# A change to a kernel

A Trainium2 kernel in raw Bass. Each change is traced through the code before it is run; then its result is given, and at the end why.

## The inputs

From the reference program:

~~~python
kernel_name = 'mk_prb_d2_jaxref_r8_7768d6'
~~~

The reference program's inputs, by name, type and shape:

~~~text
L0_attn_x: float32 [8, 256, 256]
L0_attn_Wq: float32 [2048, 256]
L0_attn_Wk: float32 [2048, 256]
L0_attn_Wv: float32 [2048, 256]
L0_attn_Wb: float32 [16, 256]
L0_attn_Wo: float32 [256, 2048]
L0_attn_conv_q: float32 [2048, 4]
L0_attn_conv_k: float32 [2048, 4]
L0_attn_conv_v: float32 [2048, 4]
L0_attn_rms_w: float32 [128]
L0_ffn_router_weight: float32 [8, 256]
L0_ffn_e_score_correction_bias: float32 [8]
L0_ffn_gate_w: float32 [8, 176, 256]
L0_ffn_up_w: float32 [8, 176, 256]
L0_ffn_down_w: float32 [8, 256, 176]
L0_ffn_shared_gate_w: float32 [352, 256]
L0_ffn_shared_up_w: float32 [352, 256]
L0_ffn_shared_down_w: float32 [256, 352]
L1_attn_w0: float32 [2, 128, 128]
L1_attn_w1: float32 [2, 128, 128]
L1_attn_w2: float32 [2, 128, 128]
L1_attn_W_qkv: float32 [256, 768]
L1_attn_W_lr: float32 [256, 6]
L1_attn_b_lr: float32 [6]
L1_attn_W_proj: float32 [256, 256]
L1_attn_onorm_w: float32 [128]
L1_ffn_gate_W: float32 [6, 256]
L1_ffn_W1: float32 [6, 256, 176]
L1_ffn_b1: float32 [6, 176]
L1_ffn_W2: float32 [6, 176, 256]
L1_ffn_b2: float32 [6, 256]
~~~

## The kernel

This version passes the check below. Parts that the changes do not touch are left out, as marked.

~~~python
from collections import namedtuple
from contextlib import ExitStack
import numpy as np
import concourse.bass as bass
from concourse import mybir
F32 = mybir.dt.float32
BF16 = mybir.dt.bfloat16
U32 = mybir.dt.uint32
ALU = mybir.AluOpType
ACT = mybir.ActivationFunctionType
AX = mybir.AxisListType
P = 128
D = 256
KD = D // P
NB, S = 8, 256
T = NB * S
NT = T // P
BLK = 512
NBLK = T // BLK
TPB = BLK // P
# ... lines 21 to 24 left out
E0, F0, NG0 = 8, 176, 4
# ... lines 26 to 33 left out
H1, CH = 2, 64
NCH = S // CH
NP = NB // 2
NM = 3
NS_A, NS_B, NS_C = 3.4445, -4.775, 2.0315
BASE_LR_INV = float(np.log(np.expm1(0.01)))
# ... lines 40 to 48 stand in the diff
    level = []
    for s in LEVELS:
        low = (i // s == j // s + 1) & ((j // s) % 2 == 0)
        halves = [v.reshape(P, -1, 2, s)[:, :, n].reshape(P, P // 2) for n, v in enumerate((low, low.T))]
        level.append(np.stack(halves, 1))
    return gram, np.stack(level, 1).astype(np.uint32)
Unit = namedtuple("Unit", "n b h")
def build(nc, a, out):
    with ExitStack() as ctx:
        def sb(name, shape, dt=F32):
            return ctx.enter_context(nc.sbuf_tensor(name, shape, dt))
        def sem(name):
            return ctx.enter_context(nc.semaphore(name))
        bank = [ctx.enter_context(nc.psum_tensor(f"bank{i}", [P, 512], F32)) for i in range(8)]
        X = sb("X", [P, NT, D])
        xnT = sb("xnT", [P, KD, T])
        ident = sb("ident", [P, P])
        identb = sb("identb", [P, P], BF16)
# ... lines 67 to 70 left out
        ln_row = sb("ln_row", [P, 2, TPB, D])
        half_neg = sb("half_neg", [P, 64])
        half_pos = sb("half_pos", [P, 64])
        wbr = sb("wbr", [P, KD, NH + E0])
        bias0 = sb("bias0", [P, E0])
# ... lines 76 to 82 stand in the diff
        xsum = sb("xsum", [P, KD, NB])
        lg = sb("lg", [1, NB, E1])
        lge = sb("lge", [1, NB, E1])
        lmx = sb("lmx", [1, NB])
        lgt = sb("lgt", [1, NB, E1, E1])
# ... lines 88 to 90 left out
        lpick = sb("lpick", [1, NB, E1])
        tw = sb("tw", [1, NB, TOP1])
        tidf = sb("tidf", [1, NB, TOP1])
        tid = sb("tid", [1, NB, TOP1], mybir.dt.int32)
        s_x = sem("x_loaded")
# ... lines 96 to 104 stand in the diff
        ln_kept0, ln_kept1 = sem("ln_kept0"), sem("ln_kept1")
        rt = sem("small_steps")
        moe_w = sem("moe_weights")
        m_gate, m_up, m_cw = sem("moe_gate"), sem("moe_up"), sem("moe_cw")
        m_silu, m_h, m_prod = sem("moe_silu"), sem("moe_h"), sem("moe_prod")
        m_down, m_added = sem("moe_down"), sem("moe_added")
        s_out = sem("stored")
        ectx = ExitStack()
        def esb(name, shape, dt=F32):
            return ectx.enter_context(nc.sbuf_tensor(name, shape, dt))
# ... lines 115 to 122 left out
        cw3 = esb("cw3", [P, NT, 3, E0], BF16)
        wg = esb("wg", [P, KD, FT0 * P])
        wu = esb("wu", [P, KD, FT0 * P])
        wd = esb("wd", [P, FT0, D])
        esel = esb("esel", [3 * E0, ROUTED], BF16)
# ... lines 128 to 133 stand in the diff
            return actx.enter_context(nc.sbuf_tensor(name, shape, dt))
        NC = 2
# ... lines 136 to 201 left out
        Q_EPS = L2_EPS * RMS_EPS * HD
# ... lines 203 to 208 stand in the diff
        wn6r = tsb("wn6r", [P, NM * H1])
        w1p = tsb("w1p", [P, NP, 4, P])
        lrz = tsb("lrz", [P, NCH, NP, 6])
        lra = tsb("lra", [P, NCH, NP, 6])
# ... lines 213 to 221 stand in the diff
        vT = tsb("vT", [P, NP, 2, P])
        th = tsb("th", [P, NP, 2, P])
# ... lines 224 to 230 stand in the diff
        gtot = tsb("gtot", [P, NP, NM * 4])
# ... lines 232 to 241 left out
        onw = tsb("onw", [P, 1])
# ... lines 243 to 245 left out
        LA = tsb("LA", [P, NP, NM, 2, P])
        wlr = tsb("wlr", [P, KD, 6])
# ... lines 248 to 253 stand in the diff
        winit = flat[:, 0:2 * nw].rearrange("p (a m h d) -> p a m h d", a=2, m=NM, h=H1)
        wisq = flat[:, 2 * nw:3 * nw].rearrange("p (m h d) -> p m h d", m=NM, h=H1)
        tT, o1T, y1 = th, th, dgate
        ydram = nc.dram_tensor("attn1_rows", (NB, S, D), F32, kind="Internal").ap()
        t_const = sem("ttt_constants")
        t_exp = sem("exponentials")
        (t_xc, t_qkv, t_silu, t_nq, t_nqr, t_nqs, t_qkn, t_turn, t_turnk, t_gate, t_act, t_oms, t_f,
         t_h, t_kl, t_grad, t_gk, t_gtk, t_gsA, t_gsD, t_tot, t_gn, t_grn, t_Xs) = (sem("t_" + n) for n in (
            "xc qkv silu qk_sum qk_norm qk_inv qk_normed turned turned_kept gates gates_kept one_minus_s factor "
            "hidden k_lr grads g_kept0 g_kept1 g_sums0 g_sums1 g_total g_norm g_inverse X_scaled").split())
        (t_T, t_Tk, t_P, t_Pk, t_A, t_Ak, t_A2, t_Bm, t_BX, t_Xn, t_upd, t_wsA, t_wsD, t_wrt, t_wsc, t_wnew, t_wturn, t_wk) = (
            sem("t_" + n) for n in ("XT XT_kept X X_kept A A_kept A2 B BX X_next w_added w_sums0 w_sums1 w_root w_scale w_new "
                                    "w_turned w_kept").split())
        (t_gq, t_sq, t_t, t_tturn, t_tk, t_o, t_ok, t_osum, t_oms2, t_oinv, t_on, t_oturn, t_oTk, t_y, t_yk, t_st) = (
            sem("t_" + n) for n in ("gate_q silu_q mixed mixed_turned mixed_kept o o_kept o_sum o_mean o_inv o_normed "
                                    "o_turned oT_kept y y_kept y_stored").split())
        t_h1 = sem("t_hidden_lr")
        t_updD = sem("t_w_added_dve")
# ... lines 272 to 280 left out
        def slot(t):
            return [(kind, m, r) for m in range(NM) for n, (kind, r) in enumerate(CHAIN) if START[m] + n == t]
# ... lines 283 to 285 left out
            return bank[2 * p + LANE[m]]
# ... lines 287 to 304 stand in the diff
        pe_proj, pe_norm, pe_gram, pe_inv, pe_solve, pe_sums, pe_y = (sem(n) for n in (
            "projected", "norms_summed", "grams", "inverse_steps", "solve_steps", "O_sums", "Y"))
        act_tap0, act_silu, act_sqq, act_kx, act_gq0, act_gq1, act_gb, act_t1, act_bv, act_u, act_ot, act_osq, act_y = (sem(n) for n in (
            "tap0", "silued", "q_squared", "KX_scaled", "Gq_first_scaled", "Gq_second_scaled", "Gb_kept", "T1_kept", "bv_kept", "u0_kept", "O_kept", "O_squared", "Y_scaled"))
        dve_conv, dve_scale, dve_gk, dve_mm, dve_res, dve_w, dve_r1, dve_mean = (sem(n) for n in (
            "conv_taps", "key_scales", "Gk_kept", "MM_updated", "residual", "u_refined", "R1", "O_sums_kept"))
        pool_sq, pool_root, pool_mask, pool_b0, pool_rm, pool_osum, pool_orms, pool_x = (sem(n) for n in (
            "k_squared", "key_norms", "Gq_masked", "first_rhs", "R_minus_u", "q_squares_added", "O_inverse_rms", "Y_added"))
        block = ctx.enter_context(nc.Block())
        xcT = xnT[:].rearrange("p k (c b s) -> p k c b s", c=NCH, b=NB)
# ... lines 315 to 321 left out
        def turned_from(n, kk, g):
            if n == 0:
                return bank[2 * (g % 2) + kk][:]
            return second_bank(g, kk)[:].rearrange("p (b c s) -> p b c s", b=2, c=NCH)
        @block.sync
        def _(sp):
            sp.sem_inc(t_st, 16)
            for g in range(NBLK):
# ... lines 330 to 336 stand in the diff
            for dst, src in ((wq1[:], "wq1"), (wlr[:], "wlr"), (blr[:], "blr"), (wpj[:], "wpj"), (onw[:], "onw"), (winit, "winit")):
                sp.dma_start(dst, a[src]).then_inc(t_const, 16)
            sp.wait_ge(m_added, 2 * NBLK + 1)
            for dst, src in ((rmsw, "rmsw"), (gmask, "gmask"), (lmask, "lmask")):
                sp.dma_start(dst[:], a[src]).then_inc(a_const, 16)
            def load_identity(u):
                need(sp, pe_solve, 12 * (u.n - NBLK) + 11)
                sp.dma_start(MM[:, u.b].rearrange("p a i t -> p (a i t)"), a["eye8"]).then_inc(w_eye[u.b], 16)
            def load_head(h):
                load_identity(Unit(NBLK * h, 0, h))
                need(sp, pe_proj, 3 * NBLK * h - 1)
                sp.dma_start(hw[:, :, KEY:QRY + 1], a["hw"][bass.ds(h, 1), :, :, KEY:QRY + 1].rearrange("o p k t c -> p (o k) t c")).then_inc(w_kq, 16)
                need(sp, dve_conv, 9 * NBLK * h - 3)
                sp.dma_start(hc[:], a["hc"][bass.ds(h, 1), :, KEY:QRY + 1].rearrange("o p t c -> p (o t) c")).then_inc(w_kqtaps, 16)
                need(sp, pe_proj, 3 * NBLK * h)
                sp.dma_start(hw[:, :, VAL:], a["hw"][bass.ds(h, 1), :, :, VAL:].rearrange("o p k t c -> p (o k) t c")).then_inc(w_v, 16)
                need(sp, dve_conv, 9 * NBLK * h)
                sp.dma_start(hcv[:], a["hc"][bass.ds(h, 1), :, VAL:].rearrange("o p t c -> p (o t) c")).then_inc(w_vtaps, 16)
                for b in range(1, NBLK):
                    load_identity(Unit(NBLK * h + b, b, h))
                need(sp, pe_y, 2 * NBLK * h)
                sp.dma_start(ho[:], a["ho"][bass.ds(h, 1)].rearrange("o p n -> p (o n)")).then_inc(w_o, 16)
# ... lines 359 to 394 stand in the diff
            def ln_turn(g):
# ... lines 396 to 411 left out
            def rate_logits(p):
# ... lines 413 to 419 left out
                if p == NP - 1:
                    last.then_inc(pe_once, 1)
# ... lines 422 to 429 stand in the diff
            pe.wait_ge(ln_kept1, NBLK + 2)
            w = NH + E0
# ... lines 432 to 435 left out
            last.then_inc(pe_once, 1)
# ... lines 437 to 441 left out
            last.then_inc(pe_once, 1)
# ... lines 443 to 656 left out
            pe.wait_ge(*t_half)
# ... lines 658 to 679 left out
            def turn_qkv(c):
                for p in range(NP):
                    pe.wait_ge(t_qkn, NP * c + p + 1)
                    pe.wait_ge(t_silu, NP * (2 * c + 1) + p + 1)
                    for j in range(4):
                        last = pe.transpose(bank[2 * p][:, j * P:(j + 1) * P], qk[:, p, j, :], ident[:])
                    last.then_inc(t_turn, 1)
                for p in range(NP):
                    pe.wait_ge(t_turnk, NP * 2 * c + p + 1)
# ... lines 689 to 694 stand in the diff
                    pe.wait_ge(t_turnk, NP * (2 * c + 1) + p + 1)
                    pe.wait_ge(t_yk, NP * c + p + 1)
                    heads(A, 2 * P, lambda h: qkT[:, p, 2 + h, :], lambda i: w02[:, p, i].rearrange("p a d -> p (a d)"), p, None)
                    heads(B, P, lambda h: vT[:, p, h, :], lambda i: wT[:, 2, p, i, :], p, t_gate)
                for half, weights in enumerate(((0, 1), (2,))):
                    for p in range(NP):
# ... lines 701 to 707 left out
                        for b in range(2):
                            rows = slice(b * CH, (b + 1) * CH)
# ... lines 710 to 714 left out
                        last.then_inc(t_grad, 1)
# ... lines 716 to 727 left out
                for t in range(SLOTS):
                    for kind, m, r in slot(t):
                        for p in range(NP):
# ... lines 731 to 739 left out
                            elif kind == "A":
                                if r == 0:
                                    pe.wait_ge(t_Tk, count("T", m, 0))
# ... lines 743 to 751 left out
                            elif kind == "P":
                                pe.wait_ge(t_Xn, count("X", m, 0))
                                turn_fours(o, XgT[:, m, p], t_P)
                    for kind, m in BESIDE.get(t, ()):
                        for p in range(NP):
                            if kind == "W":
                                pe.wait_ge(t_wnew, NP * (NM * c + m) + p + 1)
                                if m == 0:
                                    pe.wait_ge(t_Xn, NP * (2 * NM * c + nth("X", 1, 1)) + p + 1)
# ... lines 761 to 774 left out
                for p in range(NP):
                    pe.wait_ge(t_tk, NP * c + p + 1)
                    pe.wait_ge(t_wk, NP * (NM * c + 2) + p + NP + 1)
# ... lines 778 to 783 stand in the diff
                        last = pe.transpose(bank[2 * p + 1][:, h * P:(h + 1) * P], on1[:, p, h, :], ident[:])
# ... lines 785 to 790 stand in the diff
                        last = pe.matmul(bank[2 * p + 1][:, 0:D], o1T[:, p, h, :], wpj[:, h, :], start=(h == 0), stop=(h == H1 - 1))
                    last.then_inc(t_y, 1)
                if nxt:
# ... lines 794 to 799 left out
            for e in range(E1):
                for kk in range(KD):
                    last = pe.matmul(bank[7][0:1, e * NB:(e + 1) * NB], gw1[:, kk, e:e + 1], xsum[:, kk, :],
                                     start=(kk == 0), stop=(kk == KD - 1))
            last.then_inc(pe_once, 1)
            pe.wait_ge(*t_plain)
            pe.wait_ge(*f_gatek)
# ... lines 807 to 855 stand in the diff
                    last = act.activation(turned_place(1, kk, g)[:, b], turned_from(1, kk, g)[:, b], ACT.Copy,
# ... lines 857 to 862 left out
            act.activation(sig0[:].rearrange("p t e -> p (t e)"), bank[2][:, 0:NT * (NH + E0)], ACT.Sigmoid).then_inc(act_once, 1)
# ... lines 864 to 867 left out
            with act.Fori(0, NBLK) as b:
                for f in range(FT0):
                    act.wait_ge(m_gate, b * FT0 + f + 1)
                    act.wait_ge(m_h, b * FT0 + f + 1)
                    act.activation(sg0[:, f % 2, :], bank[f % 2][:], ACT.Silu).then_inc(m_silu, 1)
# ... lines 873 to 877 left out
            def silu(u, t):
                act.wait_ge(dve_conv, 9 * u.n + 3 * NTH[t] + 3)
                act.activation(raw[:, u.b % 2, t, :], cv[:, t, :], ACT.Silu).then_inc(act_silu, 1)
# ... lines 881 to 985 left out
            def silu_qk(c):
                for p in range(NP):
                    act.wait_ge(t_qkv, NP * 2 * c + p + 2)
                    act.activation(qk[:, p].rearrange("p a d -> p (a d)"), bank[2 * p][:], ACT.Silu).then_inc(t_silu, 1)
            def silu_v(c):
                for p in range(NP):
                    act.wait_ge(t_qkv, NP * (2 * c + 1) + p + 2)
                    act.activation(vv[:, p].rearrange("p a d -> p (a d)"), bank[2 * p][:, 0:2 * P], ACT.Silu).then_inc(t_silu, 1)
            def keep_turned(c):
                for p in range(NP):
                    act.wait_ge(t_turn, NP * 2 * c + p + 1)
                    act.activation(qkT[:, p].rearrange("p a d -> p (a d)"), bank[2 * p][:], ACT.Copy).then_inc(t_turnk, 1)
# ... lines 998 to 1003 stand in the diff
                    gh = bank[2 * p][:].rearrange("p (h a d) -> p h a d", h=H1, a=2)
                    act.activation(hb1[:, p], gh[:, :, 1, :], ACT.Copy)
                    act.activation(th[:, p], gh[:, :, 0, :], ACT.Tanh, scale=0.5)
                    act.activation(sg1[:, p], gh[:, :, 0, :], ACT.Silu).then_inc(t_act, 1)
                    act.wait_ge(t_act, NP * c + p + 1)
                    act.activation(th[:, p], th[:, p], ACT.Copy, scale=-0.5, bias=0.5).then_inc(t_oms, 1)
                act.activation(table[:], onesP[:, 0:1], ACT.Sqrt)
                for half, weights in enumerate(((0, 1), (2,))):
                    for p in range(NP):
                        act.wait_ge(t_grad, NP * (2 * c + half) + p + 1)
# ... lines 1014 to 1026 left out
                for t in range(SLOTS):
# ... lines 1028 to 1038 left out
                    for kind, m in BESIDE.get(t, ()):
                        if kind == "N":
# ... lines 1041 to 1045 left out
                            last.then_inc(t_wsA, 1)
# ... lines 1047 to 1054 stand in the diff
                                o = bank[2 * p + (m < 2)][:].rearrange("p (i d) -> p i d", i=4)
                                act.activation(w02[:, p, :, m, :] if m < 2 else w1p[:, p], o, ACT.Copy).then_inc(t_wk, 1)
                            elif kind == "G":
                                act.wait_ge(t_gq, NP * c + p + 1)
                                gh = bank[2 * p + 1][:].rearrange("p (h a d) -> p h a d", h=H1, a=2)
                                act.activation(sg1[:, p], gh[:, :, 0, :], ACT.Silu).then_inc(t_sq, 1)
# ... lines 1061 to 1065 left out
                    if not nxt and t == GATE_SLOT:
                        act.wait_ge(t_exp, 3)
                        act.activation(lge[:], lg[:], ACT.Exp).then_inc(t_exp, 1)
                for p in range(NP):
                    act.wait_ge(t_o, NP * c + p + 1)
# ... lines 1071 to 1076 stand in the diff
                                   scale=onw[:, 0:1]).then_inc(t_oTk, 1)
                if nxt:
                    silu_v(c + 1)
                for p in range(NP):
                    act.wait_ge(t_y, NP * c + p + 1)
                    act.activation(y1[:, p].rearrange("p a d -> p (a d)"), bank[2 * p + 1][:, 0:D], ACT.Copy).then_inc(t_yk, 1)
# ... lines 1083 to 1089 left out
            act.activation(lra[:], lra[:], ACT.Exp, scale=-1.0).then_inc(t_exp, 1)
# ... lines 1091 to 1113 stand in the diff
                    dve.wait_ge(pool_x, 2 * (UNITS - NBLK + g) + 2)
                for t in tiles:
                    last = dve.bn_stats(ln_st[:, t, :], X[:, t, :])
# ... lines 1117 to 1144 left out
            def step(ins):
                nonlocal steps
                steps += 1
                ins.then_inc(rt, 1)
                dve.wait_ge(rt, steps)
# ... lines 1150 to 1180 left out
            with dve.Fori(0, NBLK) as b:
# ... lines 1182 to 1194 left out
                for i in range(2):
                    dve.wait_ge(m_down, b * 2 + i + 2)
                    xs = X[:, bass.ds(b * TPB + 2 * i, 2), :].rearrange("p t d -> p (t d)")
# ... lines 1198 to 1316 left out
            def choose_experts():
# ... lines 1318 to 1339 left out
                dve.tensor_copy(tid[:], tidf[:]).then_inc(dve_once, 1)
                step(dve.tensor_tensor(lmx[:], tw[:, :, 0], tw[:, :, 1], ALU.add))
                step(dve.reciprocal(lmx[:], lmx[:]))
                dve.tensor_tensor(tw[:], tw[:], lmx[:].unsqueeze(2).to_broadcast([1, NB, TOP1]), ALU.mult).then_inc(dve_once, 1)
# ... lines 1344 to 1353 left out
            def norm_qk(c):
                for p in range(NP):
                    dve.wait_ge(t_nqr, NP * c + p + 1)
                    dve.tensor_scalar(nq[:, p, :], nqr[:, p, :], NORM_EPS, None, ALU.add).then_inc(t_nqs, 1)
                for p in range(NP):
                    dve.wait_ge(t_nqs, 2 * NP * c + p + 1)
                    dve.reciprocal(nqr[:, p, :], nq[:, p, :]).then_inc(t_nqs, 1)
# ... lines 1361 to 1366 stand in the diff
                    dve.scalar_tensor_tensor(RB[:, p, 0], th[:, p], 1.0, dgate[:, p], ALU.add, ALU.mult).then_inc(t_h, 1)
                for p in range(NP):
                    dve.wait_ge(t_act, NP * c + p + 1)
                    dve.wait_ge(t_st, 16 * NP * c + 16)
# ... lines 1371 to 1374 left out
                    dve.scalar_tensor_tensor(th[:, p], sg1[:, p], -1.0, th[:, p], ALU.add, ALU.mult).then_inc(t_f, 1)
# ... lines 1376 to 1378 left out
                for half, weights in enumerate(((0, 1), (2,))):
                    for p in range(NP):
                        dve.wait_ge(t_grad, NP * (2 * c + half) + p + 1)
# ... lines 1382 to 1391 left out
                for p in range(NP):
                    dve.wait_ge(t_gn, NP * c + p + 1)
                    dve.tensor_scalar(gtot[:, p, :], gnb[:, p, :], NS_EPS, None, ALU.add).then_inc(t_grn, 1)
# ... lines 1395 to 1405 left out
                for t in range(SLOTS):
                    if t == SCALE_SLOT:
                        scale(2)
                    for kind, m, r in slot(t):
                        for p in range(NP):
# ... lines 1411 to 1419 left out
                            elif kind == "U" and m == 2 and p >= NP // 2:
                                dve.wait_ge(t_Xn, NP * (2 * NM * c + nth("X", m, 1)) + p + 1)
                                dve.tensor_tensor(wT[:, m, p], wT[:, m, p], XgT[:, m, p], ALU.add).then_inc(t_updD, 1)
                    for kind, m in BESIDE.get(t, ()):
# ... lines 1424 to 1432 left out
                        elif kind == "S":
                            dve.wait_ge(t_wrt, NM * c + m + 1)
                            dve.tensor_scalar(wrt[:, m, :], wrt[:, m, :], NORM_EPS, None, ALU.add).then_inc(t_wsc, 1)
# ... lines 1436 to 1454 left out
                for p in range(NP):
                    dve.wait_ge(t_osum, NP * c + p + 1)
# ... lines 1457 to 1467 stand in the diff
            dve.tensor_copy(wn[:].rearrange("p m n (b h) -> p m (n b) h", b=2),
                            wn6r[:].rearrange("p (m h) -> p m h", m=NM).unsqueeze(2).to_broadcast([P, NM, NB, H1])).then_inc(dve_once, 1)
            dve.wait_ge(*t_w0)
# ... lines 1471 to 1477 left out
            dve.tensor_scalar(lg[:], bank[7][0:1, 0:NB * E1].rearrange("p (e b) -> p b e", e=E1), 1.0 / S, None, ALU.mult).then_inc(dve_once, 1)
# ... lines 1479 to 1484 left out
            for n in range(LOG_TERMS - 2, -1, -1):
                step(dve.scalar_tensor_tensor(y, y, 2.0 / (2 * n + 1), s2 if n else q, ALU.add, ALU.mult))
            dve.scalar_tensor_tensor(y, z, 0.0, y, ALU.max, ALU.add).then_inc(dve_once, 1)
            dve.wait_ge(*t_lrc)
# ... lines 1489 to 1528 stand in the diff
                pool.wait_ge(ln_var, g + n * NBLK + 1)
# ... lines 1530 to 1535 left out
            pool.memset(T1[:], 0.0).then_inc(pool_once, 1)
# ... lines 1537 to 1540 left out
            def add_squares(u):
# ... lines 1542 to 1544 left out
                pool.tensor_tensor(v, v, sqq[:, u.b], ALU.add).then_inc(pool_osum, 1)
# ... lines 1546 to 1548 left out
            def mask(u):
# ... lines 1550 to 1552 left out
                pool.tensor_tensor(g, g, gmask[:, P:].unsqueeze(1).unsqueeze(1).to_broadcast([P, 2, 2, P]), ALU.mult).then_inc(pool_mask, 1)
            def first_rhs(u):
                pool.wait_ge(act_bv, u.n + 1)
                pool.sem_inc(waited, 1)
# ... lines 1557 to 1566 left out
            def add_rows(u, s):
                pool.wait_ge(act_y, 2 * u.n + s + 1)
                xs = X[:, u.b * TPB + s * NC:u.b * TPB + (s + 1) * NC, :]
# ... lines 1570 to 1597 left out
            pool.memset(onesP[:], 1.0).then_inc(pool_once, 1)
            pool.wait_ge(*t_half)
# ... lines 1600 to 1612 left out
            def norm_qk(c, first=False):
# ... lines 1614 to 1616 left out
                if first:
                    pool.wait_ge(*t_plain)
                    pool.wait_ge(*t_lrc)
# ... lines 1620 to 1624 left out
            def chunk(c, nxt):
                for p in range(NP):
                    pool.wait_ge(t_act, NP * c + p + 1)
                    pool.tensor_tensor(LA[:, p, 2], hb1[:, p], sg1[:, p], ALU.mult).then_inc(t_h1, 1)
                for p in range(NP):
                    pool.wait_ge(t_h1, NP * 2 * c + p + 1)
# ... lines 1631 to 1636 stand in the diff
                            if kind == "U":
                                pool.wait_ge(t_Xn, NP * (2 * NM * c + nth("X", m, 1)) + p + 1)
                                pool.tensor_tensor(wT[:, m, p], wT[:, m, p], XgT[:, m, p], ALU.add).then_inc(t_upd, 1)
# ... lines 1640 to 1646 left out
            pool.tensor_tensor(wn6r[:], wn6[:], half_pos[:, 0:NM * H1], ALU.pow).then_inc(pool_once, 1)
            norm_qk(0, first=True)
# ... lines 1649 to 1656 stand in the diff
    def by_k(wt):
        return np.ascontiguousarray(wt.reshape(-1, P, wt.shape[1]).transpose(1, 0, 2))
    def padded(v, n):
        return np.concatenate([v, np.zeros((n - v.shape[0],) + v.shape[1:], v.dtype)], 0)
# ... lines 1661 to 1687 left out
    i["onw"] = w["L1_attn_onorm_w"].reshape(P, 1)
    w3 = np.stack([w["L1_attn_w0"], w["L1_attn_w2"], w["L1_attn_w1"]])
    i["winit"] = np.stack([w3.transpose(3, 0, 1, 2), w3.transpose(2, 0, 1, 3)], 1)
    i["gw1"] = by_k(w["L1_ffn_gate_W"].T)
# ... lines 1692 to 1701 stand in the diff
    import concourse.bacc as bacc
    from concourse.bass_utils import run_bass_kernel_spmd
    arrays = layout({k: np.asarray(v) for k, v in inputs.items()})
# ... lines 1705 to 1710 left out
~~~

## The check

Each version is built for the chip and then run in the instruction-level simulator with its race detector on. The run must end, and the outputs must be finite and agree with the reference within bounds. A version can fail by a data race, a semaphore race, a deadlock, NaN or inf, wrong values, a read of memory that it has not written, or a refusal by the build. The simulator fills memory that was never written with NaN and refuses most reads of bytes that still belong to an earlier tile.

## Change 1, to the kernel above

~~~diff
--- before.py
+++ after.py
@@ -40,9 +40,10 @@
 NORM_EPS, NS_EPS = 1e-5, 1e-7
 LOG_TERMS = 8
 E1, F1, TOP1 = 6, 176, 2
-FH = F1 - P
 FB = 4
-EW = KD * F1 + 2 + 2 * D
+FC = -(-TOP1 * F1 // P)
+FL = TOP1 * F1 - (FC - 1) * P
+FROWS = [P] * (FC - 1) + [FL]
 def attention0_masks():
     i, j = np.arange(P)[:, None], np.arange(P)[None, :]
     gram = np.concatenate([-(i < j).astype(np.float32), (i <= j).astype(np.float32)], 1)
@@ -76,7 +77,11 @@
         lt4 = sb("lt4", [P, 4, 4])
         lt8 = sb("lt8", [P, 8, 8])
         sig0 = sb("sig0", [P, NT, NH + E0])
-        cwT = sb("cwT", [3 * E0, T], BF16)
+        ones_row = sb("ones_row", [1, P])
+        twB = sb("twB", [P, NB, TOP1])
+        wcat = sb("wcat", [P, NB, FC])
+        wcat1 = sb("wcat1", [P, NB, FC])
+        owner = sb("owner", [P, TOP1, FC])
         gw1 = sb("gw1", [P, KD, E1])
         lt6 = sb("lt6", [1, E1, E1])
         iota6 = sb("iota6", [1, E1])
@@ -96,9 +101,9 @@
         s_const = sem("constants_loaded")
         pe_once, dve_once, act_once, pool_once = sem("pe_once"), sem("dve_once"), sem("act_once"), sem("pool_once")
         s_logits, s_cwturn, t_lrz, f_gate, f_wbk = ((pe_once, n + 1) for n in range(5))
-        t_w0, f_gatek, t_lrc, f_idx, f_wb = ((dve_once, n + 1) for n in range(5))
+        t_w0, f_gatek, t_lrc, f_idx, f_wb, f_wcat = ((dve_once, n + 1) for n in range(6))
         s_sig, s_cwT, t_plain = ((act_once, n + 1) for n in range(3))
-        s_half, a_eye, t_half, t_init, f_ones = ((pool_once, n + 1) for n in range(5))
+        s_half, a_eye, t_half, t_init, f_bias = ((pool_once, n + 1) for n in range(5))
         waited = sem("waited")
         ln_stats, ln_aggr, ln_var, ln_rstd = sem("ln_stats"), sem("ln_aggr"), sem("ln_var"), sem("ln_rstd")
         ln_rows, ln_turned = sem("ln_rows"), sem("ln_turned")
@@ -128,6 +133,7 @@
         sg0 = esb("sg0", [P, 2, BLK])
         pr0 = esb("pr0", [P, 2, BLK])
         hT0 = esb("hT0", [P, FT0, BLK])
+        cwT = esb("cwT", [3 * E0, T], BF16)
         ectx.close()
         actx = ExitStack()
         def asb(name, shape, dt=F32):
@@ -203,6 +209,10 @@
         tctx = ExitStack()
         def tsb(name, shape, dt=F32):
             return tctx.enter_context(nc.sbuf_tensor(name, shape, dt))
+        xc = tsb("xc", [P, KD, NP, 2, CH])
+        qk = tsb("qk", [P, NP, 4, P])
+        vv = tsb("vv", [P, NP, 2, P])
+        RB = tsb("RB", [P, NP, 2, 2, P])
         onesP = tsb("onesP", [P, P])
         table = tsb("table", [P, 1])
         wn = tsb("wn", [P, NM, NP, 4])
@@ -213,9 +223,6 @@
         lrs = tsb("lrs", [P, NCH, NP, 6])
         lrq = tsb("lrq", [P, NCH, NP, 6])
         lr = tsb("lr", [P, NCH, NP, 6])
-        xc = tsb("xc", [P, KD, NP, 2, CH])
-        qk = tsb("qk", [P, NP, 4, P])
-        vv = tsb("vv", [P, NP, 2, P])
         nq = tsb("nq", [P, NP, 4])
         nqr = tsb("nqr", [P, NP, 4])
         qkT = tsb("qkT", [P, NP, 4, P])
@@ -224,7 +231,6 @@
         sg1 = tsb("sg1", [P, NP, 2, P])
         hb1 = tsb("hb1", [P, NP, 2, P])
         dgate = tsb("dgate", [P, NP, 2, P])
-        RB = tsb("RB", [P, NP, 2, 2, P])
         XX = tsb("XX", [P, NM, NP, 2, 4, P], BF16)
         Xg, XgT = XX[:, :, :, 0], XX[:, :, :, 1]
         gsum = tsb("gsum", [P, NP, NM * 4])
@@ -248,6 +254,7 @@
         blr = tsb("blr", [P, 6])
         tctx.close()
         tq, o1, on1 = dgate, hb1, sg1
+        hg, hs = LA[:].rearrange("p a b c d -> p (a b c d)").rearrange("p (u b m s) -> u p b m s", u=2, b=2, m=FC)
         Ab = ln_row[:].rearrange("p a t d -> p (a t d)").bitcast(BF16).rearrange("p (l n b d) -> p l n b d", l=2, n=NP, b=4)
         flat = LA[:].rearrange("p a b c d -> p (a b c d)")
         nw = NM * H1 * P
@@ -287,18 +294,12 @@
         fctx = ExitStack()
         def fsb(name, shape, dt=F32):
             return fctx.enter_context(nc.sbuf_tensor(name, shape, dt))
-        ones_row = fsb("ones_row", [1, P])
-        twB = fsb("twB", [P, NB * TOP1])
-        wcur = fsb("wcur", [P, FB, TOP1])
-        ew = fsb("ew", [P, FB, TOP1, EW])
-        eb2 = fsb("eb2", [1, FB, TOP1, D])
-        wb2 = fsb("wb2", [1, FB, D])
-        hg = fsb("hg", [P, FB, TOP1, 2, S])
+        w1c = fsb("w1c", [P, FB, KD, TOP1 * F1])
+        w2c = fsb("w2c", [P, FB, FC, D + 1])
         yat = fsb("yat", [P, FB, 2, D])
         fctx.close()
         f_ew, f_yat = [sem(f"f_weights{i}") for i in range(FB)], [sem(f"f_rows{i}") for i in range(FB)]
-        f_up, f_gelu, f_hs, f_b2, f_down, f_res1, f_res, f_cur = (sem("f_" + n) for n in (
-            "up gelu weighted bias2 down residual_sum result current_weights").split())
+        f_up, f_gelu, f_hs, f_down, f_rows, f_res = (sem("f_" + n) for n in "up gelu weighted down rows_added result".split())
         a_const = sem("attn_constants")
         w_kq, w_v, w_kqtaps, w_vtaps, w_o = (sem(n + "_loaded") for n in "wkq wv kq_taps v_taps wo".split())
         w_eye = [sem(f"eye_loaded{b}") for b in range(NBLK)]
@@ -330,7 +331,7 @@
                 sp.dma_start(X[:, g * TPB:(g + 1) * TPB, :],
                              a["x"].rearrange("(t p) d -> p t d", p=P)[:, g * TPB:(g + 1) * TPB, :]).then_inc(s_x, 16)
             for dst, src in ((ident, "ident"), (wbr, "wbr"), (bias0, "bias0"), (lt4, "lt4"), (lt8, "lt8"),
-                             (identb, "identb"), (gw1, "gw1"), (lt6, "lt6"), (iota6, "iota6")):
+                             (identb, "identb"), (gw1, "gw1"), (lt6, "lt6"), (iota6, "iota6"), (owner, "owner")):
                 sp.dma_start(dst[:], a[src]).then_inc(s_const, 16)
             for dst, src in ((wg, "wg"), (wu, "wu"), (wd, "wd"), (esel, "esel")):
                 sp.dma_start(dst[:], a[src]).then_inc(moe_w, 16)
@@ -359,36 +360,49 @@
             load_head(0)
             with sp.Fori(0, NH - 1) as h:
                 load_head(h + 1)
-            with sp.Fori(0, NCH) as c:
-                for p in range(NP):
-                    sp.wait_ge(t_yk, NP * c + NP + p + 1)
-                    sp.dma_start(ydram[2 * p:2 * p + 2, bass.ds(c * CH, CH), :], y1[:, p].rearrange("q a d -> q (a d)"))\
-                      .then_inc(t_st, 16)
+            def store_rows(c, p):
+                sp.wait_ge(t_yk, NP * c + NP + p + 1)
+                sp.dma_start(ydram[2 * p:2 * p + 2, bass.ds(c * CH, CH), :], y1[:, p].rearrange("q a d -> q (a d)")).then_inc(t_st, 16)
+            def load_experts(b):
+                if b < FB:
+                    sp.wait_ge(t_grad, 2 * NP * NCH)
+                else:
+                    sp.wait_ge(f_down, b - FB + 1)
+                par, loaded = b % FB, f_ew[b % FB]
+                for k in range(TOP1):
+                    e = sp.value_load(tid[0:1, b:b + 1, k:k + 1].rearrange("p b k -> p (b k)"), min_val=0, max_val=E1 - 1)
+                    sp.dma_start(w1c[:, par, :, k * F1:(k + 1) * F1], a["ew1"][bass.ds(e, 1)].rearrange("o p k n -> p (o k) n")).then_inc(loaded, 16)
+                    at = 0
+                    while at < F1:
+                        m, row = divmod(k * F1 + at, P)
+                        n = min(F1 - at, P - row)
+                        sp.dma_start(w2c[row:row + n, par, m, :], a["ew2"][bass.ds(e, 1), at:at + n].rearrange("o f n -> (o f) n")).then_inc(loaded, 16)
+                        at += n
+                    sp.dma_start(w2c[FL + k:FL + k + 1, par, FC - 1, 0:D], a["eb2"][bass.ds(e, 1)]).then_inc(loaded, 16)
+            def load_rows(b):
+                if b >= FB:
+                    sp.wait_ge(f_rows, b - FB + 1)
+                sp.dma_start(yat[:, b % FB], ydram[b:b + 1].rearrange("o (t p) d -> p (o t) d", p=P)).then_inc(f_yat[b % FB], 16)
+            def store(b):
+                sp.wait_ge(f_res, b + 1)
+                sp.dma_start(out.rearrange("(t p) d -> p t d", p=P)[:, 2 * b:2 * b + 2, :], X[:, 2 * b:2 * b + 2, :]).then_inc(s_out, 16)
+            with sp.Fori(0, NCH - 1) as c:
+                for p in range(NP):
+                    store_rows(c, p)
+            sp.wait_ge(*f_idx)
+            for b in range(FB):
+                load_experts(b)
+            for p in range(NP):
+                store_rows(NCH - 1, p)
             sp.wait_ge(t_st, 16 * NCH * NP + 16)
-            sp.wait_ge(*f_idx)
-            def load_experts(b, par):
-                sp.wait_ge(f_down, b + 1)
-                for k in range(TOP1):
-                    e = sp.value_load(tid[0:1, bass.ds(b, 1), k:k + 1].rearrange("p b k -> p (b k)"), min_val=0, max_val=E1 - 1)
-                    sp.dma_start(ew[:, par, k, :], a["ew"][bass.ds(e, 1)].rearrange("o p n -> (o p) n")).then_inc(f_ew[par], 16)
-                    sp.dma_start(eb2[:, par, k, :], a["eb2"][bass.ds(e, 1)]).then_inc(f_ew[par], 16)
-            def load_rows(b, par):
-                sp.wait_ge(f_res, b + 1)
-                sp.dma_start(yat[:, par], ydram[bass.ds(b, 1)].rearrange("o (t p) d -> p (o t) d", p=P)).then_inc(f_yat[par], 16)
-            def store(b, par):
-                sp.wait_ge(f_res, b + FB + 1)
-                sp.dma_start(out.rearrange("(t p) d -> p t d", p=P)[:, bass.ds(2 * b, 2), :], X[:, bass.ds(2 * b, 2), :]).then_inc(s_out, 16)
-            for par in range(FB):
-                load_experts(par, par)
-                load_rows(par, par)
-            with sp.Fori(0, NB // FB - 1) as i:
-                for par in range(FB):
-                    b = i * FB + par
-                    load_experts(b + FB, par)
-                    store(b, par)
-                    load_rows(b + FB, par)
-            for par in range(FB):
-                store(NB - FB + par, par)
+            for b in range(FB):
+                load_rows(b)
+            for b in range(NB - FB):
+                load_experts(b + FB)
+                store(b)
+                load_rows(b + FB)
+            for b in range(NB - FB, NB):
+                store(b)
             sp.wait_ge(s_out, 16 * NB)
         @block.tensor
         def _(pe):
@@ -422,8 +436,7 @@
             pe.sem_inc(ln_turned, 2)
             pe.sem_inc(t_qkv, 1)
             pe.sem_inc(m_down, 1)
-            pe.sem_inc(f_down, FB)
-            pe.wait_ge(s_const, 9 * 16)
+            pe.wait_ge(s_const, 10 * 16)
             for g in range(NBLK):
                 ln_turn(g)
             pe.wait_ge(ln_kept0, NBLK + 2)
@@ -689,6 +702,35 @@
                     for h in range(H1):
                         last = pe.transpose(bank[2 * p][:, h * P:(h + 1) * P], vv[:, p, h, :], ident[:])
                     last.then_inc(t_turn, 1)
+            def spread_weights():
+                pe.wait_ge(*s_half)
+                pe.wait_ge(*f_wb)
+                pe.matmul(bank[6][:, 0:NB * TOP1], ones_row[:], tw[:].rearrange("p b k -> p (b k)"), start=True, stop=True).then_inc(pe_once, 1)
+            def up(b):
+                pe.wait_ge(f_ew[b % FB], 16 * 8 * (b // FB + 1))
+                if b == 1:
+                    pe.wait_ge(*f_wcat)
+                elif b > 1:
+                    pe.wait_ge(f_gelu, FC * (b - 1))
+                for m, rows in enumerate(FROWS):
+                    o = bank[4 * (b % 2) + 2 * (m // 2)]
+                    for kk in range(KD):
+                        last = pe.matmul(o[0:rows, (m % 2) * S:(m % 2 + 1) * S], w1c[:, b % FB, kk, m * P:m * P + rows],
+                                         xcT[:, kk, :, b, :], start=(kk == 0), stop=(kk == KD - 1))
+                    if m != 0:
+                        last.then_inc(f_up, 1)
+            def down(b):
+                pe.wait_ge(f_hs, b + 1)
+                if b < FB:
+                    pe.wait_ge(t_yk, NP * NCH + NP)
+                else:
+                    pe.wait_ge(f_res, b - FB + 1)
+                for t in range(2):
+                    for m, rows in enumerate(FROWS):
+                        k = rows if m < FC - 1 else rows + TOP1
+                        last = pe.matmul(bank[1 + 2 * (b % FB)][:, t * D:(t + 1) * D], hs[0:k, b % 2, m, t * P:(t + 1) * P],
+                                         w2c[0:k, b % FB, m, 0:D], start=(m == 0), stop=(m == FC - 1))
+                last.then_inc(f_down, 1)
             def chunk(c, nxt):
                 for p in range(NP):
                     A, B = bank[2 * p], bank[2 * p + 1]
@@ -778,6 +820,9 @@
                     heads(bank[2 * p + 1], P, lambda h: tT[:, p, h, :], lambda i: w1p[:, p, i, :], p, t_o)
                 if nxt:
                     project_qk(c + 1)
+                else:
+                    spread_weights()
+                    up(0)
                 for p in range(NP):
                     pe.wait_ge(t_on, NP * c + p + 1)
                     for h in range(H1):
@@ -785,6 +830,8 @@
                     last.then_inc(t_oturn, 1)
                 if nxt:
                     project_v(c + 1)
+                else:
+                    up(1)
                 for p in range(NP):
                     pe.wait_ge(t_oTk, NP * c + p + 1)
                     for h in range(H1):
@@ -807,49 +854,16 @@
             with pe.Fori(0, NCH - 1) as c:
                 chunk(c, True)
             chunk(NCH - 1, False)
-            pe.wait_ge(*f_ones)
-            pe.wait_ge(t_yk, NP * NCH + 4)
-            pe.wait_ge(*f_wb)
-            pe.matmul(bank[7][:, 0:NB * TOP1], ones_row[:], tw[:].rearrange("p b k -> p (b k)"), start=True, stop=True)\
-              .then_inc(pe_once, 1)
-            def up(i, par):
-                b = FB * i + par
-                pe.wait_ge(f_ew[par], 16 * 2 * TOP1 * i + 16 * 2 * TOP1)
-                pe.wait_ge(f_gelu, TOP1 * b + 2)
-                for k in range(TOP1):
-                    o = bank[2 * (par % 2) + k]
-                    for m, rows in enumerate((P, FH)):
-                        for kk in range(KD):
-                            last = pe.matmul(o[0:rows, m * S:(m + 1) * S], ew[:, par, k, kk * F1 + m * P:kk * F1 + m * P + rows],
-                                             xcT[:, kk, :, bass.ds(b, 1), :].rearrange("p c b s -> p c (b s)"), start=(kk == 0), stop=(kk == KD - 1))
-                    last.then_inc(f_up, 1)
-            def down(i, par):
-                b = FB * i + par
-                pe.wait_ge(f_hs, TOP1 * b + TOP1)
-                pe.wait_ge(f_b2, b + 1)
-                pe.wait_ge(f_res1, b + 1)
-                for t in range(2):
-                    o = bank[4 + par][:, t * D:(t + 1) * D]
-                    for k in range(TOP1):
-                        for m, rows in enumerate((P, FH)):
-                            pe.matmul(o, hg[0:rows, par, k, m, t * P:(t + 1) * P],
-                                      ew[0:rows, par, k, KD * F1 + 2 + m * D:KD * F1 + 2 + (m + 1) * D],
-                                      start=(k == 0 and m == 0), stop=False)
-                    last = pe.matmul(o, ones_row[:], wb2[:, par, :], start=False, stop=True)
-                last.then_inc(f_down, 1)
-            with pe.Fori(0, NB // FB) as i:
-                up(i, 0)
-                for par in range(FB):
-                    if par + 1 < FB:
-                        up(i, par + 1)
-                    down(i, par)
+            for b in range(NB):
+                if 0 < b < NB - 1:
+                    up(b + 1)
+                down(b)
         @block.scalar
         def _(act):
             act.sem_inc(ln_kept0, 2)
             act.sem_inc(m_silu, 2)
             act.sem_inc(t_yk, NP)
             act.sem_inc(t_wk, NP)
-            act.sem_inc(f_gelu, 2 * TOP1)
             def second_keep(g, kk):
                 act.wait_ge(ln_turned, NBLK + 2 * g + kk + 3)
                 for b in range(2):
@@ -998,6 +1012,14 @@
                 for p in range(NP):
                     act.wait_ge(t_turn, NP * (2 * c + 1) + p + 1)
                     act.activation(vT[:, p].rearrange("p a d -> p (a d)"), bank[2 * p][:, 0:2 * P], ACT.Copy).then_inc(t_turnk, 1)
+            def gelu(b):
+                if b > 1:
+                    act.wait_ge(f_hs, b - 1)
+                for m, rows in enumerate(FROWS):
+                    act.wait_ge(f_up, (FC - 1) * b + max(m, 1))
+                    o = bank[4 * (b % 2) + 2 * (m // 2)]
+                    act.activation(hg[0:rows, b % 2, m, :], o[0:rows, (m % 2) * S:(m % 2 + 1) * S], ACT.Gelu, bias=w2c[0:rows, b % FB, m, D:D + 1])\
+                       .then_inc(f_gelu, 1)
             def chunk(c, nxt):
                 for p in range(NP):
                     act.wait_ge(t_gate, NP * c + p + 1)
@@ -1047,8 +1069,8 @@
                             act.wait_ge(t_wsA, NM * c + m + 1)
                             act.wait_ge(t_wsD, NM * c + m + 1)
                             act.activation(wrt[:, m, :], wsum[:, m, :], ACT.Sqrt).then_inc(t_wrt, 1)
-                            if m == 2 and nxt:
-                                act.activation(table[:], onw[:], ACT.Silu)
+                            if m == 2:
+                                act.activation(table[:], onw[:], ACT.Silu if nxt else ACT.Gelu)
                         for p in range(NP):
                             if kind == "W":
                                 act.wait_ge(t_wturn, NP * (NM * c + m) + p + 1)
@@ -1071,6 +1093,8 @@
                     act.activation(o1[:, p].rearrange("p h d -> p (h d)"), bank[2 * p + 1][:, 0:2 * P], ACT.Copy).then_inc(t_ok, 1)
                 if nxt:
                     silu_qk(c + 1)
+                else:
+                    gelu(0)
                 for p in range(NP):
                     act.wait_ge(t_oturn, NP * c + p + 1)
                     act.activation(o1T[:, p].rearrange("p h d -> p (h d)"), bank[2 * p + 1][:, 0:2 * P], ACT.Copy,
@@ -1091,23 +1115,13 @@
             with act.Fori(0, NCH - 1) as c:
                 chunk(c, True)
             chunk(NCH - 1, False)
-            with act.Fori(0, NB // FB) as i:
-                for par in range(FB):
-                    b = FB * i + par
-                    act.wait_ge(f_down, b + 1)
-                    for k in range(TOP1):
-                        act.wait_ge(f_up, TOP1 * b + k + 1)
-                        o = bank[2 * (par % 2) + k]
-                        bias = ew[:, par, k, KD * F1:KD * F1 + 2]
-                        act.activation(hg[:, par, k, 0, :], o[:, 0:S], ACT.Gelu, bias=bias[:, 0:1])
-                        act.activation(hg[0:FH, par, k, 1, :], o[0:FH, S:2 * S], ACT.Gelu, bias=bias[0:FH, 1:2]).then_inc(f_gelu, 1)
+            for b in range(1, NB):
+                gelu(b)
         @block.vector
         def _(dve):
             dve.sem_inc(ln_kept1, 2)
             dve.sem_inc(m_h, 2)
             dve.sem_inc(m_added, 1)
-            dve.sem_inc(f_res1, FB)
-            dve.sem_inc(f_res, FB)
             def norm_stats(g, n):
                 k, tiles = g + n * NBLK, range(g * TPB, (g + 1) * TPB)
                 if n == 1:
@@ -1361,6 +1375,30 @@
                 for p in range(NP):
                     dve.wait_ge(t_nqs, 2 * NP * c + NP + p + 1)
                     dve.tensor_tensor(qk[:, p], qk[:, p], spread(nqr[:, p, :], 4), ALU.mult).then_inc(t_qkn, 1)
+            def batch_weights():
+                dve.wait_ge(*f_wbk)
+                step(dve.tensor_copy(twB[:].rearrange("p b k -> p (b k)"), bank[6][:, 0:NB * TOP1]))
+                def of(k):
+                    return (twB[:, :, k:k + 1].to_broadcast([P, NB, FC]), owner[:, k, :].unsqueeze(1).to_broadcast([P, NB, FC]))
+                step(dve.tensor_tensor(wcat1[:], *of(0), ALU.mult))
+                step(dve.tensor_tensor(wcat[:], *of(1), ALU.mult))
+                dve.tensor_tensor(wcat[:], wcat[:], wcat1[:], ALU.add).then_inc(dve_once, 1)
+            def weigh(b):
+                if b == 0:
+                    dve.wait_ge(*f_wcat)
+                    dve.wait_ge(*f_bias)
+                if b > 1:
+                    dve.wait_ge(f_down, b - 1)
+                for m, rows in enumerate(FROWS):
+                    k = rows if m < FC - 1 else rows + TOP1
+                    dve.wait_ge(f_gelu, FC * b + m + 1)
+                    last = dve.tensor_scalar(hs[0:k, b % 2, m, :], hg[0:k, b % 2, m, :], wcat[0:k, b, m:m + 1], None, ALU.mult)
+                last.then_inc(f_hs, 1)
+            def add_results(b):
+                dve.wait_ge(f_down, b + 1)
+                dve.wait_ge(f_rows, b + 1)
+                xs = X[:, 2 * b:2 * b + 2, :].rearrange("p t d -> p (t d)")
+                dve.tensor_tensor(xs, xs, bank[1 + 2 * (b % FB)][:], ALU.add).then_inc(f_res, 1)
             def chunk(c, nxt):
                 def through_silu(p):
                     dve.wait_ge(t_f, NP * c + p + 1)
@@ -1457,11 +1495,15 @@
                     dve.tensor_scalar(o1sum[:, p, :], o1sum[:, p, :], 1.0 / P, RMS_EPS, ALU.mult, ALU.add).then_inc(t_oms2, 1)
                 if nxt:
                     qk_sums(c + 1)
+                else:
+                    batch_weights()
                 for p in range(NP):
                     dve.wait_ge(t_oinv, NP * c + p + 1)
                     dve.tensor_tensor(on1[:, p], o1[:, p], spread(o1inv[:, p, :]), ALU.mult).then_inc(t_on, 1)
                 if nxt:
                     norm_qk(c + 1)
+                else:
+                    weigh(0)
             step(dve.tensor_scalar(blr[:], blr[:], BASE_LR_INV, None, ALU.add))
             qk_sums(0)
             dve.wait_ge(*t_init)
@@ -1489,40 +1531,15 @@
             with dve.Fori(0, NCH - 1) as c:
                 chunk(c, True)
             chunk(NCH - 1, False)
-            dve.wait_ge(*f_wbk)
-            step(dve.tensor_copy(twB[:], bank[7][:, 0:NB * TOP1]))
-            def weigh(i, par):
-                b = FB * i + par
-                dve.wait_ge(f_down, b + 1)
-                dve.tensor_copy(wcur[:, par, :], twB[:, bass.ds(b * TOP1, TOP1)]).then_inc(f_cur, 1)
-                dve.wait_ge(f_cur, 2 * b + 1)
-                dve.wait_ge(f_ew[par], 16 * 2 * TOP1 * i + 16 * 2 * TOP1)
-                dve.tensor_scalar(wb2[:, par, :], eb2[:, par, 0, :], wcur[0:1, par, 0:1], None, ALU.mult).then_inc(f_cur, 1)
-                dve.wait_ge(f_cur, 2 * b + 2)
-                dve.scalar_tensor_tensor(wb2[:, par, :], eb2[:, par, 1, :], wcur[0:1, par, 1:2], wb2[:, par, :], ALU.mult, ALU.add)\
-                   .then_inc(f_b2, 1)
-                for k in range(TOP1):
-                    dve.wait_ge(f_gelu, TOP1 * b + k + 1 + 2 * TOP1)
-                    w = wcur[:, par, k:k + 1]
-                    dve.tensor_scalar(hg[:, par, k, 0, :], hg[:, par, k, 0, :], w, None, ALU.mult)
-                    dve.tensor_scalar(hg[0:FH, par, k, 1, :], hg[0:FH, par, k, 1, :], w[0:FH], None, ALU.mult).then_inc(f_hs, 1)
-            def add_results(i, par):
-                b = FB * i + par
-                dve.wait_ge(f_down, b + FB + 1)
-                xs = X[:, bass.ds(b * 2, 2), :].rearrange("p t d -> p (t d)")
-                dve.tensor_tensor(xs, xs, bank[4 + par][:], ALU.add).then_inc(f_res1, 1)
-                dve.wait_ge(f_res1, b + FB + 1)
-                dve.wait_ge(f_yat[par], 16 * i + 16)
-                dve.tensor_tensor(xs, xs, yat[:, par].rearrange("p t d -> p (t d)"), ALU.add).then_inc(f_res, 1)
-            with dve.Fori(0, NB // FB) as i:
-                weigh(i, 0)
-                for par in range(FB):
-                    if par + 1 < FB:
-                        weigh(i, par + 1)
-                    add_results(i, par)
+            for b in range(NB):
+                if b > 0:
+                    weigh(b)
+                    add_results(b - 1)
+            add_results(NB - 1)
         @block.gpsimd
         def _(pool):
             pool.memset(half_pos[:], 0.5)
+            pool.memset(ones_row[:], 1.0)
             pool.memset(half_neg[:], -0.5).then_inc(pool_once, 1)
             pool.wait_ge(*s_half)
             def norm_root(g, n):
@@ -1631,6 +1648,11 @@
                     pool.tensor_tensor(LA[:, p, 2], LA[:, p, 2], lr_of(c, p, 1), ALU.mult).then_inc(t_h1, 1)
                 if nxt:
                     columns(c + 1)
+                else:
+                    pool.wait_ge(t_grad, 2 * NP * NCH)
+                    for par in range(2):
+                        last = pool.memset(hg[FL:FL + TOP1, par, FC - 1, :], 1.0)
+                    last.then_inc(pool_once, 1)
                 for t in range(SLOTS):
                     for kind, m, r in slot(t):
                         for p in range(NP if m < 2 else NP // 2):
@@ -1649,8 +1671,10 @@
             with pool.Fori(0, NCH - 1) as c:
                 chunk(c, True)
             chunk(NCH - 1, False)
-            pool.wait_ge(t_st, 16 * NCH * NP + 16)
-            pool.memset(ones_row[:], 1.0).then_inc(pool_once, 1)
+            for b in range(NB):
+                pool.wait_ge(f_yat[b % FB], 16 * (b // FB + 1))
+                xs = X[:, 2 * b:2 * b + 2, :].rearrange("p t d -> p (t d)")
+                pool.tensor_tensor(xs, xs, yat[:, b % FB].rearrange("p t d -> p (t d)"), ALU.add).then_inc(f_rows, 1)
 def layout(w):
     f = np.float32
     bf = mybir.dt.np(BF16)
@@ -1692,10 +1716,10 @@
     r = np.arange(E1)
     i["lt6"] = (r[None, :] < r[:, None]).astype(f)[None]
     i["iota6"] = r.astype(f)[None]
-    b1 = padded(w["L1_ffn_b1"].T, 2 * P).reshape(2, P, E1).transpose(2, 1, 0)
-    w1 = w["L1_ffn_W1"].reshape(E1, KD, P, F1).transpose(0, 2, 1, 3).reshape(E1, P, KD * F1)
-    w2 = np.stack([padded(w["L1_ffn_W2"][e], 2 * P).reshape(2, P, D).transpose(1, 0, 2).reshape(P, 2 * D) for e in range(E1)])
-    i["ew"] = np.concatenate([w1, b1, w2], 2)
+    i["ew1"] = w["L1_ffn_W1"].reshape(E1, KD, P, F1).transpose(0, 2, 1, 3)
+    i["ew2"] = np.concatenate([w["L1_ffn_W2"], w["L1_ffn_b1"][:, :, None]], 2)
+    rows = np.arange(FC * P).reshape(FC, P).T
+    i["owner"] = np.stack([(rows // F1 == k) & (rows < TOP1 * F1) | (rows == TOP1 * F1 + k) for k in range(TOP1)], 1).astype(f)
     i["eb2"] = w["L1_ffn_b2"]
     return {k: np.ascontiguousarray(v) for k, v in i.items()}
 def kernel(**inputs):
~~~

### Trace

**Step 1. The hunks, in order.**
- Constants: FC = ceil(352/128) = 3, FL = 352 - 256 = 96, FROWS = [128, 128, 96].
- sb: `cwT` leaves; `ones_row`, `twB`, `wcat`, `wcat1`, `owner` enter. Semaphores: `f_wcat` is dve_once 6, `f_bias` is pool_once 5.
- `cwT` joins the tail of ectx. `xc`, `qk`, `vv`, `RB` move to the head of tctx.
- `hg`, `hs` become views of `LA`. fctx holds `w1c`, `w2c`, `yat`.
- sync: ten constants; expert loads begin inside the last chunk; the last `store_rows` is split off.
- tensor: `spread_weights`, `up`, `down`. scalar: `gelu`, Gelu table. vector: `batch_weights`, `weigh`, `add_results`. gpsimd: ones into hg, row adds. layout: `ew1`, `ew2`, `owner`.
- The initial increments of f_down, f_gelu, f_res1 and f_res go.

**Step 2. Space and overlay.** Does an early load hit live bytes? Head of tctx: xc 4096 + qk 8192 + vv 4096 + RB 8192 = 24576 B. w1c is 4·2·352·4 = 11264 and w2c is 4·3·257·4 = 12336, together 23600 B. The early loads therefore touch only xc, qk, vv and RB. `sp.wait_ge(t_grad, 2 * NP * NCH)` is 32, and each chunk adds 8, so this is the end of the last gradients, which are the last printed consumers. yat spans 23600 to 31792, over the RB tail, onesP, wn and part of w1p; it is loaded after `t_st` 16·16+16 = 272, when all y rows have been stored. That closes it.

**Step 3. cwT in ectx.** sb changes by -4096 + about 792 B, so later bases drop about 3.3 KB while the end of ectx rises about 0.8 KB. The loads of wlr, onw and winit run before the m_added wait, so they must lie past ectx. With the printed tensors alone, onw lies about 89 KB into tctx, before the unprinted lines that must also hold w02 and wT. Printed ectx members, with 14 tiles in FT0, come to about 88 KB. The rest of ectx and the waits before `pool.memset(T1[:], 0.0)` are left out; no printed line shows an overlap.

**Step 4. hg and hs.** LA has 4·3·2·128 = 3072 floats = 2·2·3·256, so s = 256. Unpacking the view over u needs iteration of an access pattern; nothing printed shows it refused. The Pool memset waits t_grad 32 and sets partitions 96:98. Gelu writes 0:96 of the same block, which is disjoint. Gelu follows f_up, and `up` follows the gradients on TensorE, where matmuls complete in program order, so LA is dead by then.

**Step 5. Load counts.** k=0: one w1c, w2c pieces of 128 and 48, one eb2. k=1: one w1c, pieces of 80 (m=1, row 48) and 96 (m=2), one eb2. That is 4 + 4 = 8, matching `16 * 8 * (b // FB + 1)`. The bias column covers rows 0:96 of m=2, and the bias read uses exactly these. Rows 96 and 97 take eb2 in 0:D, which `down` reads with k = 98. owner gives these rows weight k, since 352 = 2·128 + 96. All are written before they are read.

**Step 6. PSUM in the last chunk.** Does up(0), in banks 0 and 2, hit a pending read? Before it, TensorE waits t_tk and t_wk for all four p, and the m=2 W keeps read banks 2p. The o heads, turns and y use odd banks. spread_weights writes bank 6 after the same waits. up(1) uses banks 4 and 6 and first waits f_wcat, raised after `batch_weights` has copied bank 6. `down` uses 1, 3, 5, 7; for b < 4 it waits t_yk 20 = 4 + 16, every y kept. Later b waits f_res b-3, so add_results(b-4) has released the bank. By the Trainium skill's PSUM page, a start clears the bits of a whole bank but not its data; here each group stops before its neighbour in the bank starts.

**Step 7. Up and gelu counts.** `up` raises f_up at m=1 and m=2, two per b. gelu waits 2b+1, 2b+1, 2b+2, so bank halves 0 and 1 are read only after both were written. For b=2: up waits f_gelu 3, which is gelu(0) done; gelu waits f_hs 1; weigh waits f_down 1. For b=7: f_gelu 18, f_hs 6, f_down 6. Each names b-2, matching the parity buffers.

**Step 8. Deadlock.** PE: up0, up1, down0, up2, down1, … up7, down6, down7. DVE: weigh0, weigh1, add0, weigh2, add1, …. down(4) needs add0, which follows weigh1. up(4) needs load(4), which needs f_down 1. SP then does store(0), needing f_res 1, which needs f_rows 1 from load_rows(0), issued earlier. In the chunk, up(0) waits only on SP loads after f_idx, which precedes f_wb on DVE; batch_weights needs only bank 6; weigh(0) needs gelu(0). No cycle.

**Step 9. Reuse of expert buffers.** load_experts(b+4) waits down(b); down(b) follows f_hs, which follows all three gelus of b, which read the bias column. yat reuse waits f_rows. The DVE add waits f_rows before touching X, and the store waits f_res. This replaces the removed f_res1 chain.

**Step 10. Small operands.** Is ones_row ready? Its memset lies between half_pos and the half_neg memset that raises s_half. ones_row occupies partition 0, which core 0 serves, and the GPSIMD page lets each core start an instruction only after its share of the previous one. half_neg's completion covers core 0. owner: PE waits s_const 160 before the first ln_turn, and DVE's f_wbk wait comes after that. Any other s_const wait is unprinted. batch_weights uses `step` between dependent ops, and weigh(0) waits f_wcat before the scalar read. dve_once and pool_once increments keep the declared order.

**Step 11. Weighing.** No printed line yields a fault. The riskiest new access is the expert load over xc, qk, vv and RB during the last chunk, closed by the t_grad 32 wait and by 23600 < 24576. What remains is cwT's new place against hidden early writers, and the unpacking of the view. The forecast is a pass.

Verdict before the run: it passes the check (chance of passing: 80 in 100).

### Result

The version was refused by the build.

~~~text
AssertionError: Cannot rearrange SBTensorHandle or PSumTensorHandle across different partitions
  line 1732, in kernel: build(nc, aps, out)
  line 257, in build: hg, hs = LA[:].rearrange("p a b c d -> p (a b c d)").rearrange("p (u b m s) -> u p b m s", u=2, b=2, m=FC)
~~~

## Trying a fix

The message has two frames: line 1732 is the call of `build` in `kernel`, and line 257 is the assignment of `hg, hs`. Its first rearrange keeps `p` in front and flattens `LA` to 3072 elements per partition. Its second, `"p (u b m s) -> u p b m s"`, puts `u` ahead of `p`, so that plain tuple unpacking can split the two halves. On an SBUF tensor the leading axis is the partitions, and the assertion refuses to move it. The change wrote this line. Step 4 checked the size, 2·2·2·3·256 bytes short of nothing as 2·2·3·256 = 3072 elements, and doubted only the unpacking. A repair must keep `p` first; it can pick the halves by index on a later axis, as `Xg` and `XgT` do. All users expect axes p, b, m, s, so the definition is the one place to mend. The other printed rearranges that move a leading axis are of DRAM tensors.

~~~diff
--- before.py
+++ after.py
@@ -255,5 +255,6 @@
         tctx.close()
         tq, o1, on1 = dgate, hb1, sg1
-        hg, hs = LA[:].rearrange("p a b c d -> p (a b c d)").rearrange("p (u b m s) -> u p b m s", u=2, b=2, m=FC)
+        hgs = LA[:].rearrange("p a b c d -> p (a b c d)").rearrange("p (u b m s) -> p u b m s", u=2, b=2, m=FC)
+        hg, hs = hgs[:, 0], hgs[:, 1]
         Ab = ln_row[:].rearrange("p a t d -> p (a t d)").bitcast(BF16).rearrange("p (l n b d) -> p l n b d", l=2, n=NP, b=4)
         flat = LA[:].rearrange("p a b c d -> p (a b c d)")
~~~

With `p` leading, both rearranges stay inside a partition, and `hgs[:, 0]` and `hgs[:, 1]` give the intended halves of 1536 elements with axes p, b, m, s. No bytes, counts or waits change. The build stopped at line 257, so everything after it is still untried: the place of `cwT` beside left-out tensors, sixteen unrolled `value_load` calls, and the early loads over `xc` to `RB`. The printed waits cover the last, so a pass is likelier than not. Chance of passing: 77 in 100.

The patched version failed with a data race.

~~~text
RaceCondition: Serialization hazard (Pool instruction with Q7 core 0 writing SBUF partitions 96-111 then Pool instruction with Q7 core 6 writing SBUF partitions 96-111): the earlier instruction is Pool instruction #944 and engine Pool is only synchronized with Pool instructions through #942 when the current instruction issues; two Q7 cores both reading, or both writing, the same 16 SBUF partitions at the same time can corrupt data and hang the Pool engine (seen on trn2 hardware). Make the Pool engine wait for the earlier instruction's completion before it issues the current one.
Earlier instruction:
I-9692 :  PL Memset out=[dt.float32@LA_set+296192:[[3072, 2], [1, 256]]] mode=Const constant=1065353216  update:S[pool_once]++1
Current instruction:
[cut]
~~~

### A second try, on top of the first

The first fault is gone: the build now gets past the view, and the simulator reports a second one that it hid. In a Pool compute instruction the Q7 cores count from the operand's start partition. The memset of `hg[FL:FL + TOP1, par, FC - 1, :]` starts at partition 96, so core 0 serves 96-111. A Pool instruction over all partitions gives them to core 6. I-9692, with value bits 1065353216, which are 1.0, and `pool_once`, is the last of the two memsets, #944. Pool goes on to the slot loop with knowledge only through #942, before both. The current instruction is cut; likely it is one of the `U` adds. The change added the memsets with no wait behind them. Pool must wait for their end before the loop: `f_bias` is `pool_once` at 5, raised by exactly this memset.

~~~diff
--- before.py
+++ after.py
@@ -1655,4 +1655,5 @@
                         last = pool.memset(hg[FL:FL + TOP1, par, FC - 1, :], 1.0)
                     last.then_inc(pool_once, 1)
+                    pool.wait_ge(*f_bias)
                 for t in range(SLOTS):
                     for kind, m, r in slot(t):
~~~

The wait stands between the second memset and every later Pool instruction. The first memset uses the same core 0, so it is done as well. Printed increments of `pool_once` are `half_neg`, `T1`, `onesP`, `wn6r` and this one, so 5 is reached, and Pool waits only on its own issued work. The message placed Pool in step through #942, so the work before the memsets is covered. The risk left is a further fault in the tail, which has not yet run to its end. Chance of passing: 77 in 100.

The patched version passed the check.

The last run confirms both patches for the check; the patched version was not run on a chip. Without a repair of the view there is no build. The added wait cures the clash of Pool cores, and gives up only the overlap of the fill with the next Pool work. In the first cause, "2·2·2·3·256 bytes short of nothing as 2·2·3·256 = 3072 elements" is false: 2·2·2·3·256 is 6144; the view holds 2·2·3·256 = 3072 elements. The second cause's victim is a guess, as the message's current instruction is cut.

## Why change 1 failed

The tries had both causes right. For the view, the assertion's rule decides, and the Trainium skill's SBUF page agrees: an engine operand takes its partitions from dim 0 alone. Before the change `hg` was a tensor of its own, allocated with `P` first.

For the fill, the Trainium skill's GPSIMD page gives the other rule: consecutive Pool instructions are no barrier between cores. The printed Pool memsets of the old version started at partition 0.

On a chip. The build refuses this version, so no program exists and nothing reaches a chip.

The trace in hindsight. Step 4 reached both places and missed the fault at both. Of the view it says: "Unpacking the view over u needs iteration of an access pattern; nothing printed shows it refused." Where `p` lands in `u p b m s` was never asked, though the printed SBUF views `winit`, `wisq`, `Ab` and `xcT` keep `p` first. Step 11 repeated that doubt, and its "No printed line yields a fault" is false: the line that defines `hg, hs` is printed and stops the build.

Of the fill at 96:98 it checked that Gelu writes other partitions, but not which core does the writing, nor what Pool issues next. Step 10 applied the rule that each core goes ahead alone to `ones_row`, where the start is partition 0, and did not carry it to this memset.

Other counts hold on recount: 23600 against 24576 bytes, 8 loads per batch, and the semaphore values of step 7. The last run passed with these lines as the change wrote them.

To carry over. When a change makes a new view of an SBUF or PSUM tensor, check that the partition axis stays first in each `rearrange` output, and select an axis split from the free dimension by index after it. When two Pool instructions start at different partitions, count the cores of each from its own start. If different cores both read or both write the same 16 partitions, or one reads what the other wrote, make Pool wait for the earlier instruction's completion before it issues the later one.
